# Reverse the fields of most tiles so that products broadcast x over runs of vid, and re-plan the store slots, cuts and load stretches

A Trainium2 kernel in Tile, reviewed for correctness before it was run.

## The reference

~~~python
import numpy as np
import jax
import jax.numpy as jnp
def _softmax(x, axis=-1):
    return jax.nn.softmax(x, axis=axis)
def _gelu(x):
    return jax.nn.gelu(x, approximate=True)
def _silu(x):
    return jax.nn.silu(x)
def _sigmoid(x):
    return jax.nn.sigmoid(x)
def _layernorm(x, axis=-1, eps=1e-5):
    m = jnp.mean(x, axis=axis, keepdims=True)
    v = jnp.var(x, axis=axis, keepdims=True)
    return (x - m) / jnp.sqrt(v + eps)
def _scatter_add(tgt, idx, src, axis=0):
    return tgt.at[idx].add(src)
def _segment_sum(src, seg, n):
    return jax.ops.segment_sum(src, seg, n)
kernel_name = 'mk_rec_standalone_d1_rec_730d6a'
def setup_inputs(seed: int = 0):
    np.random.seed(seed)
    _w = jnp.asarray
    def _rec_inputs():
        import jax
        import jax.numpy as jnp
        _rk = jax.random.key(seed)
        r_x = 7.22013e-05 + 1.00017 * jax.random.normal(jax.random.fold_in(_rk, 1), (4096, 32, 64), jnp.float32)
        return r_x
    r_x = _rec_inputs()
    def _L0_rec_setup():
        import jax, jax.numpy as jnp
        import numpy as np
        NUM_FIELDS = 32
        EMBED_DIM = 64
        BATCH = 4096
        key = jax.random.key(seed)
        kx, kw = jax.random.split(key)
        x = jax.random.normal(kx, (BATCH, NUM_FIELDS, EMBED_DIM), dtype=jnp.float32)
        std = float(np.sqrt(2.0 / (EMBED_DIM + EMBED_DIM)))
        W = jax.random.normal(kw, (EMBED_DIM, EMBED_DIM), dtype=jnp.float32) * std
        return {'x': x, 'W': W}
    _L0_rec_all = _L0_rec_setup()
    _L0_rec_in = {k: v for k, v in _L0_rec_all.items() if k in ('W', )}
    del _L0_rec_all
    return {
        "r_x": r_x,
        "L0_rec_W": _L0_rec_in["W"],
    }
def reference(r_x, L0_rec_W):
    import jax
    import jax.numpy as jnp
    def _L0_rec_ref(x, W):
        import jax, jax.numpy as jnp
        import numpy as np
        NUM_FIELDS = 32
        EMBED_DIM = 64
        BATCH = 4096
        vid = jnp.einsum('bfd,de->bfe', x, W)
        F_ = x.shape[1]
        idx_i, idx_j = jnp.triu_indices(F_, k=1)
        return x[:, idx_i, :] * vid[:, idx_j, :]
    y = _L0_rec_ref(r_x, L0_rec_W)
    return y
~~~

## The kernel before

This version passed the check below.

~~~python
from bisect import bisect_right
from itertools import accumulate
import numpy as _np
import concourse.bacc as _bacc
import concourse.bass as bass
from concourse import mybir
from concourse.bass_utils import run_bass_kernel_spmd as _run
F32 = mybir.dt.float32
MULT = mybir.AluOpType.mult
P = 128
D = 64
C = 128
F = 32
NT = 16
NP = F * (F - 1) // 2
BANK = 4
UNITS = 446
WALKS = [(range(1), 0, 32), (range(1, 6), 286, 32), (range(6, 11), 128, -32), (range(11, 16), 286, 32)]
PLACE = [first + step * k for tiles, first, step in WALKS for k in range(len(tiles))]
HEAD = range(6), [(16, 16), (286, 128), (414, 16), (430, 16)]
STRETCHES = [
    (range(6, 11), [(32, 128), (0, 32)]),
    (range(11, 16), [(286, 128), (414, 32)]),
]
FRESH = [tiles[0] for tiles, _ in STRETCHES]
SLOTS = [
    (120, 32), (128, 158), (104, 32), (80, 136), (64, 222), (120, 32), (128, 158), (128, 16),
    (128, 144), (128, 0), (128, 128), (112, 0), (112, 112), (120, 224), (104, 120), (120, 0),
    (96, 254), (128, 126), (120, 0), (128, 254), (128, 126), (112, 0), (112, 302), (128, 174),
    (128, 302), (128, 174), (112, 302), (96, 174), (96, 270), (72, 366), (120, 174), (128, 310),
    (128, 160), (128, 294), (128, 128), (112, 310), (128, 96), (128, 294), (112, 96),
    (128, 256), (128, 64), (120, 192), (128, 312), (120, 32), (128, 152), (104, 182), (120, 32),
    (128, 158), (128, 16), (128, 144), (128, 0), (128, 128), (112, 0), (104, 112), (120, 216),
    (128, 88), (112, 238), (128, 0), (128, 128), (112, 256), (128, 0), (120, 128), (128, 248),
    (104, 0), (128, 120), (128, 254), (120, 0),
]
CUTS = {
    3: (22,), 5: (104,), 6: (64,), 7: (16,), 8: (14,), 10: (16,), 28: (32,), 31: (56,),
    32: (14,), 33: (16,), 34: (32,), 36: (32,), 37: (16,), 39: (38,), 40: (32,), 47: (24,),
    48: (16,), 49: (14,), 50: (16,), 51: (16,), 53: (16,), 55: (24,), 57: (88,),
}
LOAD_BEHIND = [24, 45]
SP_SLOTS = len(SLOTS) - 6
PAD = 24
PAD0 = 8
STARTS = [0, *accumulate(n for n, _ in SLOTS)]
def by_block():
    def within(lo):
        yield "step", lo, 2, 1, 0
        for k in range(2):
            yield "step", lo, 4, 2, k
        for i in (lo, lo + 8):
            yield "row", i + 4, i, 4, 4
        yield "row", lo + 8, lo, 8, 8
    yield from within(0)
    yield "row", 16, 0, 16, 16
    yield from within(16)
def products(at, ends):
    for kind, a, b, c, d in by_block():
        if kind == "row":
            rows, n, i0, di, j0, dj = c, d, b, 0, a, 1
        else:
            rows, n, i0, di, j0, dj = 16 // b, c, a, b, a + c + d, b
        r = k = 0
        while r < rows:
            room = ends[bisect_right(ends, at)] - at
            if k or room < n:
                m, w = 1, min(n - k, room)
            else:
                m, w = min(rows - r, room // n), n
            yield at, m, w, i0 + r * di + k, di, j0 + r * dj, dj
            at += m * w
            if k + w == n:
                r, k = r + m, 0
            else:
                k += w
HALF = F // 2
def fields(tiles, lo, n):
    return [(t, u - PLACE[t]) for u in range(lo, lo + n) for t in tiles if 0 <= u - PLACE[t] < F]
class Track:
    def __init__(self):
        self.store = [None] * UNITS
        self.read = [0] * UNITS
    def stores(self, lo, hi):
        return sorted({s for s in self.store[lo:hi] if s is not None})
    def reads(self, lo, hi):
        return max(self.read[lo:hi])
class Queue:
    def __init__(self, engine, dve):
        self.engine, self.dve = engine, dve
        self.seen, self.products = set(), 0
    def after_products(self, n):
        if n > self.products:
            self.engine.wait_ge(self.dve, n)
            self.products = n
    def after(self, s, known_to_product=None):
        if s.num not in self.seen and not (known_to_product and known_to_product <= self.products):
            self.engine.wait_ge(s, 16)
        self.seen.add(s.num)
class Products:
    def __init__(self, engine, dve):
        self.engine, self.dve = engine, dve
        self.steps = []
    def add(self, waits, earliest, *operands):
        self.steps.append((waits, earliest, operands))
    def emit(self):
        waits = [dict(w) for w, _, _ in self.steps]
        for k, (_, earliest, _) in enumerate(self.steps):
            w = waits[k]
            for s in sorted(w, key=lambda s: (s.name not in ("pe", "dve"), s.name)):
                if len(w) == 1:
                    break
                for b in range(k - 1, max(k - 6, earliest - 1), -1):
                    if not waits[b].keys() - {s} and (s is not self.dve or w[s] <= b):
                        waits[b][s] = w.pop(s)
                        break
        seen = {}
        for w, (_, _, operands) in zip(waits, self.steps):
            for s, n in w.items():
                if n > seen.get(s.num, 0):
                    self.engine.wait_ge(s, n)
                    seen[s.num] = n
            self.engine.tensor_tensor(*operands, MULT).then_inc(self.dve, 1)
def build(nc, x0, x, out):
    whole = nc.alloc_sbuf_tensor("mem", [P, 1 + UNITS, C], F32).ap()
    w, mem = whole[:, 0, :], whole[:, 1:, :]
    vid = nc.alloc_psum_tensor("vid", [P, F, C], F32).ap()
    go = nc.alloc_semaphore("go")
    pe = nc.alloc_semaphore("pe")
    dve = nc.alloc_semaphore("dve")
    sems = [go, pe, dve]
    def sem(name):
        sems.append(nc.alloc_semaphore(name))
        return sems[-1]
    track = Track()
    loaded = {}
    stored = []
    sp, act = Queue(nc.sync, dve), Queue(nc.scalar, dve)
    def load(q, dst, src, name, fields):
        s = sem(name)
        q.engine.dma_start(dst, src).then_inc(s, 16)
        for t, f in fields:
            loaded[t, f] = s
        return s
    ws = load(act, whole[:, : 1 + HALF, :], x0[:, : 1 + HALF, :], "x0", [(0, f) for f in range(HALF)])
    at = 0
    first_read = {}
    def stretch(q, tiles, runs, name):
        nonlocal at
        made = []
        for r, (lo, n) in enumerate(runs):
            q.after_products(track.reads(lo, lo + n))
            for k in track.stores(lo, lo + n):
                q.after(stored[k], first_read.get(k))
            made.append(load(q, mem[:, lo : lo + n, :], x[:, at : at + n, :], f"{name}{r}", fields(tiles, lo, n)))
            for u in range(lo, lo + n):
                track.store[u] = None
                track.read[u] = 0
            at += n
        return made
    held = stretch(act, *HEAD, "h")[-2], 16
    for tiles, first, step in WALKS:
        with nc.tensor.Fori(0, len(tiles)) as k:
            for b in range(F // BANK):
                if b % (HALF // BANK) == 0:
                    nc.tensor.wait_ge(go, 1)
                    nc.tensor.sem_inc(go, -1)
                nc.tensor.matmul(
                    vid[:, b * BANK : b * BANK + BANK, :],
                    lhsT=w,
                    rhs=mem[:, bass.ds(k * step + (first + b * BANK), BANK), :],
                    start=True,
                    stop=True,
                ).then_inc(pe, 1)
    ends = sorted({*STARTS, *(STARTS[k] + c for k, cuts in CUTS.items() for c in cuts)})
    vector = Products(nc.vector, dve)
    done = 0
    bank_read = [0] * (F // BANK)
    dve_pe = dve_dve = 0
    slot = 0
    waiting = list(LOAD_BEHIND)
    stretches = list(STRETCHES)
    for t in range(NT):
        place = PLACE[t]
        for b in range(0, F // BANK, HALF // BANK):
            for s in [ws, *(loaded[t, f] for f in range(b * BANK, b * BANK + HALF))]:
                act.after(s)
            act.after_products(max(bank_read[b : b + HALF // BANK]))
            nc.scalar.sem_inc(go, 1)
        xt = mem[:, place : place + F, :]
        start = done
        for pos, m, n, i, di, j, dj in products(t * NP, ends):
            begin = STARTS[slot]
            size, lo = SLOTS[slot]
            u = lo + pos - begin
            o = mem[:, u : u + m * n, :]
            if m == 1:
                left = xt[:, i : i + n, :]
                right = vid[:, j : j + 1, :].to_broadcast([P, n, C])
            else:
                o = o.rearrange("p (m w) c -> p m w c", m=m)
                right = vid[:, j : j + (m - 1) * dj + 1 : dj, :].unsqueeze(2).to_broadcast([P, m, n, C])
                if di == 0:
                    left = xt[:, i : i + n, :].unsqueeze(1).to_broadcast([P, m, n, C])
                else:
                    left = xt.rearrange("p (m d) c -> p m d c", d=di)[:, i // di : i // di + m, i % di : i % di + n, :]
            waits = {}
            need = t * (F // BANK) + (j + (m - 1) * dj) // BANK + 1
            if need > dve_pe:
                waits[pe] = dve_pe = need
            for s in track.stores(u, u + m * n):
                if s not in first_read:
                    waits[stored[s]] = 16
                    first_read[s] = done + 1
            if track.reads(u, u + m * n) > dve_dve:
                waits[dve] = dve_dve = track.reads(u, u + m * n)
            vector.add(waits, done if t == 0 else start if t in FRESH else 0, o, left, right)
            done += 1
            for r in range(m):
                for f in range(i + r * di, i + r * di + n):
                    track.read[place + f] = done
                bank_read[(j + r * dj) // BANK] = done
            if pos + m * n == begin + size:
                if held is not None:
                    nc.sync.wait_ge(*held)
                    held = None
                q = sp if slot < SP_SLOTS else act
                q.after_products(done)
                s = sem(f"s{slot}")
                q.engine.dma_start(out[:, begin : begin + size, :], mem[:, lo : lo + size, :]).then_inc(s, 16)
                stored.append(s)
                for u in range(lo, lo + size):
                    track.store[u] = slot
                slot += 1
                if waiting and waiting[0] == slot:
                    waiting.pop(0)
                    tiles, runs = stretches.pop(0)
                    stretch(sp, tiles, runs, f"g{slot}_")
                    held = pe, tiles[0] * (F // BANK) + 1
    vector.emit()
    *landed, final = stored
    for k, s in enumerate(landed):
        act.after(s, first_read.get(k))
    numbers = sorted(s.num for s in sems)
    assert numbers == list(range(numbers[0], numbers[-1] + 1)) and final.num == numbers[-1]
    nc.scalar.sem_clear(range(numbers[0], numbers[-1]))
    nc.sync.wait_ge(final, 16)
    nc.sync.sem_inc(final, -16)
def pairs():
    for _, m, n, i, di, j, dj in products(0, [NP]):
        for r in range(m):
            for k in range(n):
                yield i + r * di + k, j + r * dj
_INS = ["r_x", "L0_rec_W"]
_OUTS = [((4096, 496, 64), "float32")]
def kernel(**inputs):
    nc = _bacc.Bacc("TRN2", target_bir_lowering=False, num_devices=1, dynamic_dma_scratch_size=256)
    x = _np.asarray(inputs["r_x"])
    w = _np.asarray(inputs["L0_rec_W"])
    x = x.reshape(2, NT, C, F, D).transpose(0, 4, 1, 3, 2).reshape(P, NT, F, C)
    w2 = _np.zeros((P, P), _np.float32)
    w2[:D, :D] = w
    w2[D:, D:] = w
    x0 = _np.concatenate([w2[:, None], x[:, 0, :HALF]], 1)
    x0 = _np.pad(x0, ((0, 0), (0, PAD0), (0, 0)))
    order = [t * F + f for tiles, runs in (HEAD, *STRETCHES) for lo, n in runs for t, f in fields(tiles, lo, n)]
    x = _np.pad(x.reshape(P, NT * F, C)[:, order], ((0, 0), (0, PAD), (0, 0)))
    arrays, args = {}, []
    for name, a in zip((_INS[1] + "_x0", _INS[0]), (x0, x)):
        a = _np.ascontiguousarray(a)
        arrays[f"in_{name}_dram"] = a
        args.append(nc.dram_tensor(f"in_{name}_dram", a.shape, F32, kind="ExternalInput").ap())
    args.append(nc.dram_tensor("out_0_dram", (P, NT * NP + PAD, C), F32, kind="ExternalOutput").ap())
    build(nc, *args)
    r = _run(nc, [arrays], core_ids=[0])
    got = r.results[0]["out_0_dram"][:, : NT * NP].reshape(2, D, NT, NP, C)
    place = {p: k for k, p in enumerate((i, j) for i in range(F) for j in range(i + 1, F))}
    res = _np.empty((2, NT, C, NP, D), _np.float32)
    order = [place[p] for p in pairs()]
    for t in range(NT):
        res[:, t][:, :, order] = got[:, :, t].transpose(0, 3, 2, 1)
    return res.reshape(_OUTS[0][0])
~~~

## The change

The products are regrouped so that one x field is broadcast over a contiguous run of `vid`, and so that the first half of the PSUM banks falls free before a tile ends and the next tile's matmuls can start early. Tiles marked `UP` hold their fields in reverse order. The middle walk, which steps downwards through memory, keeps the natural order and visits the banks as 4 to 7, then 0 to 3. Output slots may now be filled from the top down (negative sizes), with new slot, cut and load tables. The host undoes the order through `positions(t)`.

~~~diff
--- before.py
+++ after.py
@@ -14,68 +14,93 @@
 NT = 16
 NP = F * (F - 1) // 2
 BANK = 4
 UNITS = 446
-WALKS = [(range(1), 0, 32), (range(1, 6), 286, 32), (range(6, 11), 128, -32), (range(11, 16), 286, 32)]
-PLACE = [first + step * k for tiles, first, step in WALKS for k in range(len(tiles))]
-HEAD = range(6), [(16, 16), (286, 128), (414, 16), (430, 16)]
+WALKS = [
+    (range(1), 0, 32, True),
+    (range(1, 6), 286, 32, True),
+    (range(6, 11), 128, -32, False),
+    (range(11, 16), 286, 32, True),
+]
+PLACE = [first + step * k for tiles, first, step, _ in WALKS for k in range(len(tiles))]
+UP = [up for tiles, _, _, up in WALKS for _ in tiles]
+HEAD = range(6), [(16, 16), (286, 124), (410, 36)]
 STRETCHES = [
-    (range(6, 11), [(32, 128), (0, 32)]),
-    (range(11, 16), [(286, 128), (414, 32)]),
+    (range(6, 11), [(36, 124), (0, 36)]),
+    (range(11, 16), [(286, 124), (410, 36)]),
 ]
 FRESH = [tiles[0] for tiles, _ in STRETCHES]
 SLOTS = [
-    (120, 32), (128, 158), (104, 32), (80, 136), (64, 222), (120, 32), (128, 158), (128, 16),
-    (128, 144), (128, 0), (128, 128), (112, 0), (112, 112), (120, 224), (104, 120), (120, 0),
-    (96, 254), (128, 126), (120, 0), (128, 254), (128, 126), (112, 0), (112, 302), (128, 174),
-    (128, 302), (128, 174), (112, 302), (96, 174), (96, 270), (72, 366), (120, 174), (128, 310),
-    (128, 160), (128, 294), (128, 128), (112, 310), (128, 96), (128, 294), (112, 96),
-    (128, 256), (128, 64), (120, 192), (128, 312), (120, 32), (128, 152), (104, 182), (120, 32),
-    (128, 158), (128, 16), (128, 144), (128, 0), (128, 128), (112, 0), (104, 112), (120, 216),
-    (128, 88), (112, 238), (128, 0), (128, 128), (112, 256), (128, 0), (120, 128), (128, 248),
-    (104, 0), (128, 120), (128, 254), (120, 0),
+    (96, 32), (128, 128), (96, 32), (-112, 174), (-112, 32), (128, 144), (128, 6), (-128,
+    158), (-128, 30), (-128, 173), (128, 2), (128, 158), (-128, 30), (-128, 185), (-128,
+    57), (-128, 208), (-128, 80), (-128, 238), (128, 2), (128, 130), (128, 265), (128, 1),
+    (-128, 278), (-128, 286), (-112, 174), (-128, 318), (-128, 174), (128, 302), (128, 153),
+    (-128, 318), (128, 141), (128, 269), (128, 96), (-128, 318), (-128, 141), (128, 269),
+    (128, 77), (112, 205), (128, 318), (-128, 58), (-128, 189), (128, 40), (-128, 158),
+    (-128, 12), (128, 140), (128, 0), (-128, 158), (-128, 30), (-128, 170), (128, 0), (-128,
+    190), (-128, 42), (-128, 214), (-128, 62), (128, 190), (128, 42), (-128, 233), (128, 0),
+    (128, 128), (128, 272), (128, 0), (-128, 128), (128, 256),
 ]
 CUTS = {
-    3: (22,), 5: (104,), 6: (64,), 7: (16,), 8: (14,), 10: (16,), 28: (32,), 31: (56,),
-    32: (14,), 33: (16,), 34: (32,), 36: (32,), 37: (16,), 39: (38,), 40: (32,), 47: (24,),
-    48: (16,), 49: (14,), 50: (16,), 51: (16,), 53: (16,), 55: (24,), 57: (88,),
+    1: (32,), 3: (16, 30), 4: (16,), 5: (28,), 6: (16, 26), 7: (14,), 8: (24,), 9: (12,),
+    10: (16, 28), 11: (15,), 12: (24,), 13: (27,), 14: (27,), 15: (16,), 16: (16,), 17: (16,
+    30), 22: (12,), 23: (8,), 25: (32,), 27: (16,), 28: (16,), 29: (16,), 30: (12,), 32:
+    (40,), 33: (48,), 34: (45,), 35: (48,), 41: (16,), 42: (112,), 45: (12,), 46: (16,), 47:
+    (24,), 48: (12,), 49: (16, 30), 50: (16,), 51: (40,), 52: (24,), 54: (16, 24), 55:
+    (16,), 56: (32,), 57: (42,),
 }
-LOAD_BEHIND = [24, 45]
-SP_SLOTS = len(SLOTS) - 6
+LOAD_BEHIND = [23, 42]
+SP_SLOTS = len(SLOTS) - 3
 PAD = 24
 PAD0 = 8
-STARTS = [0, *accumulate(n for n, _ in SLOTS)]
-def by_block():
-    def within(lo):
-        yield "step", lo, 2, 1, 0
-        for k in range(2):
-            yield "step", lo, 4, 2, k
-        for i in (lo, lo + 8):
-            yield "row", i + 4, i, 4, 4
-        yield "row", lo + 8, lo, 8, 8
-    yield from within(0)
-    yield "row", 16, 0, 16, 16
-    yield from within(16)
-def products(at, ends):
-    for kind, a, b, c, d in by_block():
-        if kind == "row":
-            rows, n, i0, di, j0, dj = c, d, b, 0, a, 1
-        else:
-            rows, n, i0, di, j0, dj = 16 // b, c, a, b, a + c + d, b
+STARTS = [0, *accumulate(abs(n) for n, _ in SLOTS)]
+def by_block(up):
+    def step(b, c, d):
+        return F // b, c, 0, b, c + d, b
+    def row(x, v, n, rows):
+        return rows, n, v, 0, x, 1
+    for rows, n, v, dv, x, dx in (
+        row(8, 0, 8, 8),
+        row(4, 0, 4, 4),
+        row(12, 8, 4, 4),
+        row(16, 0, 16, 8),
+        step(2, 1, 0),
+        step(4, 2, 0),
+        step(4, 2, 1),
+        row(20, 16, 4, 4),
+        row(28, 24, 4, 4),
+        row(24, 0, 16, 8),
+        row(24, 16, 8, 8),
+    ):
+        if not up:
+            v = F - 1 - (v + (rows - 1) * dv + n - 1)
+            x = F - 1 - (x + (rows - 1) * dx)
+        yield rows, n, v, dv, x, dx
+def products(t, ends):
+    at = t * NP
+    for rows, n, v, dv, x, dx in by_block(UP[t]):
         r = k = 0
         while r < rows:
             room = ends[bisect_right(ends, at)] - at
             if k or room < n:
                 m, w = 1, min(n - k, room)
             else:
                 m, w = min(rows - r, room // n), n
-            yield at, m, w, i0 + r * di + k, di, j0 + r * dj, dj
+            yield at, m, w, x + r * dx, dx, v + r * dv + k, dv
             at += m * w
             if k + w == n:
                 r, k = r + m, 0
             else:
                 k += w
+def spot(slot, pos, n):
+    size, _ = SLOTS[slot]
+    off = pos - STARTS[slot]
+    return off if size > 0 else -size - off - n
+ENDS = sorted({*STARTS, *(STARTS[k] + c for k, cuts in CUTS.items() for c in cuts)})
 HALF = F // 2
+def banks(up):
+    half = list(range(HALF // BANK))
+    return half + [b + HALF // BANK for b in half] if up else [b + HALF // BANK for b in half] + half
 def fields(tiles, lo, n):
     return [(t, u - PLACE[t]) for u in range(lo, lo + n) for t in tiles if 0 <= u - PLACE[t] < F]
 class Track:
     def __init__(self):
@@ -106,14 +131,12 @@
     def emit(self):
         waits = [dict(w) for w, _, _ in self.steps]
         for k, (_, earliest, _) in enumerate(self.steps):
             w = waits[k]
-            for s in sorted(w, key=lambda s: (s.name not in ("pe", "dve"), s.name)):
-                if len(w) == 1:
-                    break
+            if self.dve in w and len(w) > 1:
                 for b in range(k - 1, max(k - 6, earliest - 1), -1):
-                    if not waits[b].keys() - {s} and (s is not self.dve or w[s] <= b):
-                        waits[b][s] = w.pop(s)
+                    if not waits[b].keys() - {self.dve} and w[self.dve] <= b:
+                        waits[b][self.dve] = w.pop(self.dve)
                         break
         seen = {}
         for w, (_, _, operands) in zip(waits, self.steps):
             for s, n in w.items():
@@ -157,13 +180,14 @@
                 track.store[u] = None
                 track.read[u] = 0
             at += n
         return made
-    held = stretch(act, *HEAD, "h")[-2], 16
-    for tiles, first, step in WALKS:
+    stretch(act, *HEAD, "h")
+    held = None
+    for tiles, first, step, up in WALKS:
         with nc.tensor.Fori(0, len(tiles)) as k:
-            for b in range(F // BANK):
-                if b % (HALF // BANK) == 0:
+            for i, b in enumerate(banks(up)):
+                if i % (HALF // BANK) == 0:
                     nc.tensor.wait_ge(go, 1)
                     nc.tensor.sem_inc(go, -1)
                 nc.tensor.matmul(
                     vid[:, b * BANK : b * BANK + BANK, :],
@@ -171,42 +195,44 @@
                     rhs=mem[:, bass.ds(k * step + (first + b * BANK), BANK), :],
                     start=True,
                     stop=True,
                 ).then_inc(pe, 1)
-    ends = sorted({*STARTS, *(STARTS[k] + c for k, cuts in CUTS.items() for c in cuts)})
     vector = Products(nc.vector, dve)
     done = 0
     bank_read = [0] * (F // BANK)
     dve_pe = dve_dve = 0
     slot = 0
     waiting = list(LOAD_BEHIND)
     stretches = list(STRETCHES)
     for t in range(NT):
-        place = PLACE[t]
-        for b in range(0, F // BANK, HALF // BANK):
-            for s in [ws, *(loaded[t, f] for f in range(b * BANK, b * BANK + HALF))]:
+        place, order = PLACE[t], banks(UP[t])
+        for h in range(0, F // BANK, HALF // BANK):
+            half = order[h : h + HALF // BANK]
+            for s in [ws, *(loaded[t, b * BANK + f] for b in half for f in range(BANK))]:
                 act.after(s)
-            act.after_products(max(bank_read[b : b + HALF // BANK]))
+            act.after_products(max(bank_read[b] for b in half))
             nc.scalar.sem_inc(go, 1)
         xt = mem[:, place : place + F, :]
         start = done
-        for pos, m, n, i, di, j, dj in products(t * NP, ends):
+        for pos, m, n, i, di, j, dj in products(t, ENDS):
             begin = STARTS[slot]
-            size, lo = SLOTS[slot]
-            u = lo + pos - begin
+            size, lo = abs(SLOTS[slot][0]), SLOTS[slot][1]
+            u = lo + spot(slot, pos, m * n)
             o = mem[:, u : u + m * n, :]
             if m == 1:
-                left = xt[:, i : i + n, :]
-                right = vid[:, j : j + 1, :].to_broadcast([P, n, C])
+                left = xt[:, i : i + 1, :].to_broadcast([P, n, C])
+                right = vid[:, j : j + n, :]
             else:
                 o = o.rearrange("p (m w) c -> p m w c", m=m)
-                right = vid[:, j : j + (m - 1) * dj + 1 : dj, :].unsqueeze(2).to_broadcast([P, m, n, C])
-                if di == 0:
-                    left = xt[:, i : i + n, :].unsqueeze(1).to_broadcast([P, m, n, C])
+                left = xt[:, i : i + (m - 1) * di + 1 : di, :].unsqueeze(2).to_broadcast([P, m, n, C])
+                if dj == 0:
+                    right = vid[:, j : j + n, :].unsqueeze(1).to_broadcast([P, m, n, C])
                 else:
-                    left = xt.rearrange("p (m d) c -> p m d c", d=di)[:, i // di : i // di + m, i % di : i % di + n, :]
+                    right = vid.rearrange("p (m d) c -> p m d c", d=dj)[:, j // dj : j // dj + m, j % dj : j % dj + n, :]
             waits = {}
-            need = t * (F // BANK) + (j + (m - 1) * dj) // BANK + 1
+            used = range(j // BANK, (j + (m - 1) * dj + n - 1) // BANK + 1)
+            landed = {f // HALF * (HALF // BANK) for f in (i, i + (m - 1) * di)}
+            need = t * (F // BANK) + max(order.index(b) for b in {*used, *landed}) + 1
             if need > dve_pe:
                 waits[pe] = dve_pe = need
             for s in track.stores(u, u + m * n):
                 if s not in first_read:
@@ -216,17 +242,17 @@
                 waits[dve] = dve_dve = track.reads(u, u + m * n)
             vector.add(waits, done if t == 0 else start if t in FRESH else 0, o, left, right)
             done += 1
             for r in range(m):
-                for f in range(i + r * di, i + r * di + n):
-                    track.read[place + f] = done
-                bank_read[(j + r * dj) // BANK] = done
+                track.read[place + i + r * di] = done
+            for b in used:
+                bank_read[b] = done
             if pos + m * n == begin + size:
                 if held is not None:
                     nc.sync.wait_ge(*held)
                     held = None
                 q = sp if slot < SP_SLOTS else act
-                q.after_products(done)
+                q.after_products(done + (slot == 0))
                 s = sem(f"s{slot}")
                 q.engine.dma_start(out[:, begin : begin + size, :], mem[:, lo : lo + size, :]).then_inc(s, 16)
                 stored.append(s)
                 for u in range(lo, lo + size):
@@ -234,8 +260,9 @@
                 slot += 1
                 if waiting and waiting[0] == slot:
                     waiting.pop(0)
                     tiles, runs = stretches.pop(0)
+                    sp.after(stored[-2])
                     stretch(sp, tiles, runs, f"g{slot}_")
                     held = pe, tiles[0] * (F // BANK) + 1
     vector.emit()
     *landed, final = stored
@@ -245,20 +272,24 @@
     assert numbers == list(range(numbers[0], numbers[-1] + 1)) and final.num == numbers[-1]
     nc.scalar.sem_clear(range(numbers[0], numbers[-1]))
     nc.sync.wait_ge(final, 16)
     nc.sync.sem_inc(final, -16)
-def pairs():
-    for _, m, n, i, di, j, dj in products(0, [NP]):
+def positions(t):
+    for pos, m, n, i, di, j, dj in products(t, ENDS):
+        slot = bisect_right(STARTS, pos) - 1
+        at = STARTS[slot] + spot(slot, pos, m * n)
         for r in range(m):
             for k in range(n):
-                yield i + r * di + k, j + r * dj
+                p = i + r * di, j + r * dj + k
+                yield tuple(F - 1 - f for f in p) if UP[t] else p, at + r * n + k
 _INS = ["r_x", "L0_rec_W"]
 _OUTS = [((4096, 496, 64), "float32")]
 def kernel(**inputs):
     nc = _bacc.Bacc("TRN2", target_bir_lowering=False, num_devices=1, dynamic_dma_scratch_size=256)
     x = _np.asarray(inputs["r_x"])
     w = _np.asarray(inputs["L0_rec_W"])
     x = x.reshape(2, NT, C, F, D).transpose(0, 4, 1, 3, 2).reshape(P, NT, F, C)
+    x = _np.stack([x[:, t, ::-1] if UP[t] else x[:, t] for t in range(NT)], 1)
     w2 = _np.zeros((P, P), _np.float32)
     w2[:D, :D] = w
     w2[D:, D:] = w
     x0 = _np.concatenate([w2[:, None], x[:, 0, :HALF]], 1)
@@ -272,11 +303,13 @@
         args.append(nc.dram_tensor(f"in_{name}_dram", a.shape, F32, kind="ExternalInput").ap())
     args.append(nc.dram_tensor("out_0_dram", (P, NT * NP + PAD, C), F32, kind="ExternalOutput").ap())
     build(nc, *args)
     r = _run(nc, [arrays], core_ids=[0])
-    got = r.results[0]["out_0_dram"][:, : NT * NP].reshape(2, D, NT, NP, C)
+    got = r.results[0]["out_0_dram"][:, : NT * NP].reshape(2, D, NT * NP, C)
     place = {p: k for k, p in enumerate((i, j) for i in range(F) for j in range(i + 1, F))}
     res = _np.empty((2, NT, C, NP, D), _np.float32)
-    order = [place[p] for p in pairs()]
     for t in range(NT):
-        res[:, t][:, :, order] = got[:, :, t].transpose(0, 3, 2, 1)
+        order = [0] * NP
+        for p, at in positions(t):
+            order[place[p]] = at
+        res[:, t] = got[:, :, order].transpose(0, 3, 2, 1)
     return res.reshape(_OUTS[0][0])
~~~

## The check

The check is the build for the chip, then a run in the instruction-level simulator with its race detector on. The run must end, and the outputs must be finite and agree with the reference within bounds. The ways it can end:

A. it passes
B. a data race: two accesses to the same memory (SBUF, PSUM or DRAM) that nothing orders
C. a semaphore race: a wait that different increments can meet, or an increment or clear that is not ordered with a wait and can change what the wait sees
D. deadlock or hang: instructions wait on each other for ever, whether the build finds the cycle, the simulator stops, or the run times out
E. NaN or inf turns up in an output or on the way
F. wrong values: finite, but they differ from the reference by more than the check allows
G. a read of memory that was never written or still holds another tile's data, or an access out of bounds
H. the build refuses the kernel: no space, an operand or instruction that the hardware rules do not allow, or a check of the builder such as low-precision accumulation
I. the chip stops the program with an error

## The review, before the run

**Index algebra.** The eleven blocks hold 64+16+16+128+16+16+16+16+16+128+64 = 496 pairs and cover every x > v once. For a tile that is not `UP`, the mirror gives x < v. For example, `step(4, 2, 1)` becomes x = 4r, v = 4r+2 and 4r+3, and the slice `j % dj : j % dj + n` is 2:4, in range. The `63` slots sum to 63·128 − 128 = 7936 = 16·496. Device and host share `ENDS`, `products` and `spot`, so top-down slots decode the way they were written. `UP` pairs become `F - 1 - f`, matching the reversed `x`.

**Operands.** `left` is now the operand with three free dimensions and a zero step, and `right` repeats a contiguous run. The roles are swapped from the version that passed. There is still one SBUF input and one PSUM input.

**Early overwriting of x.** No code guards future reads; only the table does, so it was walked by hand.
- Slots 0–5 stay in units 32–285. Slot 6 (6–133) starts in tile 1, after tile 0 is dead.
- Slots 9, 13, 15 and 17 end at 300, 312, 335 and 365, behind live tiles at 318, 350, 350 and 382.
- Slot 20 begins at position 2464, 16 products before tile 4 ends. Those go to 265–280; unit 382 is reached only after 117 products.
- Slot 39 runs downwards. Its 96 products in tile 9 fill 90–185, above live x at 32–63. Slot 43 puts 80 products of tile 10 in 60–139, above 0–31.
- Slots 42, 44 and 46 end at or below 285, clear of the second stretch at 286. Slot 59 reaches 382 only in tile 15.

**Load before product read.** x may now lie in the later half. `landed` adds that half's first bank to `need`, so the chain load, ACT wait, `go`, `pe`, DVE wait holds. For tile 0, x = 16–23 needs pe ≥ 5.

**PE reads against overwriting.** The step blocks touch all eight banks, so DVE has waited for pe ≥ 8(t+1) before any unit of tile t is reused. That also covers the one field per tile that no product reads as x.

**PSUM reuse.** `used` spans every bank a product reads, and `bank_read` feeds `act.after_products(max(bank_read[b] for b in half))`. At 5→6 and 10→11 the first half waits for the last product, which is safe. PE and `need` use the same `banks(up)` order.

**Slot reuse and loads.** DVE waits on each overlapping store once, through `first_read`. The first stretch overwrites stores 21, 19 and 18: 21 and 19 are waited on, and 18 is known through a product of slot 21. The second overwrites stores 38 and 40, plus unit 317 of store 35, which is known.

**Deadlock, the least trusted place.** After slot 22, SP holds further stores until pe ≥ 49, which needs all of tile 5. Slot 23 (286–413) ends exactly at 2976, and tile 5 needs no store beyond 22. After slot 41, SP holds for pe ≥ 89, which needs all of tile 10. Slots 42 (158–285) and 43 (12–139) do not overlap each other and wait only on stores up to 41, already issued. The first store waits for product `done + 1`, the first of slot 1 (128–255), which is independent of slot 0.

**Moved waits.** Only `dve` waits move, to a step with `w[self.dve] <= b`, so no product waits on itself. Leaving the others in place only makes them later, still before their own product.

**Semaphores.** Before `sem_clear`, ACT has all products, and hence pe = 128 and every `go` consumed. It knows every earlier store directly or through a product. SP's new wait `sp.after(stored[-2])` precedes later SP stores that ACT knows have landed. `s62` is allocated last, so the assert holds.

**Space and numerics.** SBUF stays at 447·512 bytes per partition, and the fp32 arithmetic is unchanged.

Chances: A 88%, B 4%, C 1%, D 2%, E 0.5%, F 2%, G 0.5%, H 1.5%, I 0.5%.
Forecast: A

## The result

The version passed the check. It also gave the right result on a Trainium2 chip.

## Which parts matter

Each of these was run through the same check:

- the change without its part at lines 161 to 175 (from `held = stretch(act, *HEAD, "h")[-2], 16`) of the kernel before: was refused by the build ("ValueError: too many values to unpack (expected 3) /   line 305, in kernel: build(nc, *args) /   line 185, in build: for tiles, first, step in WALKS:")

## Why

The version passed the check and gave the right result on a Trainium2 chip. The one run with a part left out was refused with "too many values to unpack (expected 3)". It shows only that `WALKS` and its loop must change together, and it tests no ordering. The rest rests on the code, and each slip below is not run.

**x from a half that has not landed.** DVE never waits on a load semaphore. It relies on the chain load, `act.after(s)`, `nc.scalar.sem_inc(go, 1)`, matmul, `pe`. Two of the new blocks pair x from the later half with `vid` from the earlier one. In tile 0, `row(16, 0, 16, 8)` reads x 16 to 23 against v 0 to 15. The banks used give only pe ≥ 4, which proves the first `go`. The line `landed = {f // HALF * (HALF // BANK) for f in (i, i + (m - 1) * di)}` adds bank 4, so `need` becomes 5. Without it, these products could read x before its load had landed.

**PSUM reuse.** A product now reads a run of `vid` that can span several banks. `used` covers them all, `for b in used:` records the product for each, and `act.after_products(max(bank_read[b] for b in half))` holds the next tile's matmuls. The old line recorded one bank per row, that of `j + r * dj`. Here it would give the same ACT waits, because no row's run crosses a half and ACT takes the maximum over the half. `used` does matter in `need`: with its first bank alone, the first product of tile 0, which reads `vid` 0 to 7, would wait for one matmul where it needs two.

**Bank order.** For tiles 6 to 10 PE runs banks 4 to 7 first. PE, ACT and `need` all take the order from `banks(up)`. With an unpermuted index in `need`, bank 0 would count as pe 1 of its tile although it is the fifth matmul.

**Units reused for output.** `track` records past reads and stores; nothing stops a slot from overwriting x that later products need. Only the table does. Slot 39 fills 185 down to 90 with its 96 products of tile 9, while the x of tiles 10 and 9 lies in 0 to 63. Slot 43 fills 139 down to 60 with its 80 products of tile 10, while that tile's x lies in 0 to 31. A reservation starting too low could give wrong values.

PE's reads of `mem` are covered separately. The step blocks touch every bank, so DVE has waited for all eight matmuls of a tile before that tile's units are reused.

**Top-down slots and decoding.** In a slot of negative size the chunks descend while each chunk ascends, so the cuts now change the order in DRAM. Device and host both take chunks from `products(t, ENDS)` and places from `spot`. The old `pairs()`, which ignored cuts, could not decode this.

**Held stores.** After slot 22, SP waits for pe ≥ 6·8 + 1 = 49 before its next store. The first matmul of tile 6 needs the last product of tile 5. Slot 23 ends at 2976 = 6·496, and tile 5 needs no store beyond 22. After slot 41 the value is 89, and slots 42 and 43 do not overlap. Slots that needed a held store would have closed a cycle.

The evidence does not settle which of these lines the check depends on. Nor does it settle whether `sp.after(stored[-2])`, which waits early for a store (21, then 40) that `stretch` waits for anyway, or the first store's `done + (slot == 0)` matters for correctness.

## On a chip

The chip run shown gave the right result, so little stays open for this version; repeated runs and other timings are not shown. By the Trainium skill's page on PSUM, two engines touching the same bank in the same 32-partition quadrant at once is reported as an error and not arbitrated. The `pe` waits and `bank_read` are what keep PE's writes and DVE's reads of one bank apart.

## The review in hindsight

The forecast was right. The deciding steps were to follow x from the later half through `landed` to "pe ≥ 5", and to check the tile boundary 2976, and the ranges of slots 42 and 43, against the held stores. These closed the load race and the likeliest deadlock with numbers.

The review also saw that no code guards the future reads of x, and went to the slot table instead. It printed only part of that walk. Slots 24 to 38, for example, get no figures except where a load overwrites them, so for those the text asserts more than it shows. The passing check covers them; the review on paper does not.

It named the held stores as the place of least trust. The hand-made slot table deserved as much suspicion, because a wrong number there meets no assert in the printed code.

## What to carry to other kernels

When a change swaps which operand is a run and which is broadcast, recompute for each operand which banks it spans and which load must have landed. Here `used` and `landed` carry that. Where a hand-planned table reuses memory and the tracker knows only past accesses, compare each reservation with data that is still to be read, counting the products up to the tile boundary. When chunks may be laid down in reverse, the decoder must use the same cuts as the writer. A run that fails on unpacking a changed tuple says nothing about ordering.
